# A change to a kernel

A Trainium2 kernel in Tile. Each change is traced through the code before it is run; then its result is given, and at the end why.

## The inputs

From the reference program:

~~~python
kernel_name = 'mk_cond_seq_d4_seqx_r4_8acaa7'
~~~

The reference program's inputs, by name, type and shape:

~~~text
x: float32 [16, 256, 256]
itok_B_0_15: int32 [16]
itok_B_34_63: int32 [16]
fside_Bx16xSxS_0: float32 [16, 16, 256, 256]
itok_B_0_2: int32 [16]
condB_dt: float32 [16]
mask_Bx1xSxS_bk0: bool [16, 1, 256, 256]
L0_cond_down_W: float32 [64, 256]
L0_cond_down_b: float32 [64]
L0_cond_up_W: float32 [256, 64]
L0_cond_up_b: float32 [256]
L0_cond_expert_W: float32 [16, 64, 64]
L0_cond_expert_b: float32 [16, 64]
L0_cond_domain_emb: float32 [16, 64]
L0_cond_ln_gamma: float32 [256]
L0_cond_ln_beta: float32 [256]
L1_cond_W_ada: float32 [256, 512]
L1_cond_b_ada: float32 [512]
L1_cond_Wq: float32 [256, 256]
L1_cond_bq: float32 [256]
L1_cond_Wk: float32 [256, 256]
L1_cond_bk: float32 [256]
L1_cond_Wv: float32 [256, 256]
L1_cond_bv: float32 [256]
L1_cond_Wo: float32 [256, 256]
L1_cond_bo: float32 [256]
L1_cond_W1: float32 [256, 1024]
L1_cond_b1: float32 [1024]
L1_cond_W2: float32 [1024, 256]
L1_cond_b2: float32 [256]
L1_cond_g2: float32 [256]
L1_cond_beta2: float32 [256]
L2_cond_w1_nr: float32 [256, 256]
L2_cond_b1_nr: float32 [256]
L2_cond_w2_nr: float32 [256, 256]
L2_cond_b2_nr: float32 [256]
L2_cond_w1_tsr: float32 [256, 256]
L2_cond_b1_tsr: float32 [256]
L2_cond_w2_tsr: float32 [256, 256]
L2_cond_b2_tsr: float32 [256]
L2_cond_w1_sr: float32 [256, 512]
L2_cond_b1_sr: float32 [512]
L2_cond_w2_sr: float32 [512, 256]
L2_cond_b2_sr: float32 [256]
L2_cond_w3_sr: float32 [256, 256]
L2_cond_b3_sr: float32 [256]
L2_cond_gamma: float32 [256]
L2_cond_beta: float32 [256]
L3_cond_A_grid: float32 [2, 256, 256]
L3_cond_B_grid: float32 [3, 256, 256]
~~~

## The kernel

This version passes the check below. Parts that the changes do not touch are left out, as marked.

~~~python
import math
from contextlib import ExitStack
import numpy as np
import concourse.bass as bass
import concourse.tile as tile
from concourse import mybir
from concourse._compat import with_exitstack
from concourse.masks import make_identity
F32 = mybir.dt.float32
F32R = mybir.dt.float32r
BF16 = mybir.dt.bfloat16
I32 = mybir.dt.int32
# ... lines 13 to 16 left out
P = 128
B, S, D = 16, 256, 256
NC = S // P
E, A = 16, 64
H, HD = 16, 16
HB = 4
F = 1024
NF = F // P
EPS = 1e-5
# ... lines 26 to 45 left out
def _columns():
    half = D // 2
# ... lines 48 to 59 left out
for _name, _n in (
# ... lines 61 to 70 left out
    ("beta2", NC),
    ("b1_sr", NC),
    ("b2_sr", NC),
    ("b1_branch", 3 * NC),
):
    COLUMN[_name] = (COLUMNS, COLUMNS + _n)
    COLUMNS += _n
SHIFTS = []
# ... lines 79 to 85 stand in the diff
        self.table = None
    def add(self, gen, at, per):
        self.chains.append([gen, (self.after, 1), at, 1.0 / per, None, False])
    def take(self):
        at = min(self.free_at)
        n = self.free_at.index(at)
        self.after = max(self.after, at)
        self.free_at[n] = math.inf
# ... lines 94 to 96 left out
    def use(self, engine, cost, after=0.0):
        end = max(self.clock[engine], self.after, after) + cost
        self.clock[engine] = end
        return end + self.LAG[engine]
    def pe(self, cost, after=0.0):
        self.spent += cost
        return self.use("PE", cost, after)
    def dve(self, cost, after=0.0):
        return self.use("DVE", cost, after)
    def act(self, cost, after=0.0, table=None):
        if table and table != self.table:
            self.table = table
            cost += 1.3
        return self.use("ACT", cost, after)
    def pool(self, cost, after=0.0):
        return self.use("POOL", cost, after)
    def dma(self, cost, after=0.0, queue="SP", issue=0.85):
        issued = self.use(queue, issue, after)
        begin = max(self.clock["DMA"], issued)
        self.clock["DMA"] = begin + cost
        return begin + cost + self.LAG["DMA"]
    def start(self, chain):
        at, n = chain[1]
        return max(at, self.clock["PE"], self.bank(n) if n else 0.0)
    def run(self, shifts=()):
        shifts = list(shifts)
        while self.chains:
            while shifts and shifts[0][0] <= self.clock["PE"]:
                _, name, by = shifts.pop(0)
# ... lines 126 to 130 left out
            now = self.clock["PE"] + 0.05
# ... lines 132 to 136 left out
            self.after, self.spent = max(c[1][0], self.clock["PE"] if not ready else 0.0), 0.0
# ... lines 138 to 148 left out
def chain_kernel(ctx: ExitStack, tc: tile.TileContext, t: dict, out: bass.AP):
# ... lines 150 to 152 left out
    flow = Flow(BANKS)
    const = ctx.enter_context(tc.tile_pool(name="const", bufs=1))
    pp = ctx.enter_context(tc.tile_pool(name="ps", bufs=1, space=PSUM))
    def fixed(name, shape, dtype=F32, pool=const):
        return pool.tile(shape, dtype, name=name, tag=name)
    def load(name, src, shape, dtype=F32, engine=None, pool=const):
        got = fixed(name, shape, dtype, pool)
        (engine or nc.scalar).dma_start(out=got, in_=src)
# ... lines 161 to 166 left out
    def misc(name, shape):
        numbers[name] = n = flow.take()
        return pp.tile(shape, F32, name=name, tag=f"m{n}")
    def free(name, at):
        flow.free_at[numbers.pop(name)] = at
        return at
    SIDES = 3
    xp = ctx.enter_context(tc.tile_pool(name="xp", bufs=2))
    side = ctx.enter_context(tc.tile_pool(name="side", bufs=SIDES))
    vas = [fixed(f"c_va{i}", [P, NC, H // 2, 4, HD]) for i in range(2)]
    for va in vas[::-1]:
        nc.vector.memset(va, 0.0)
    def idle(*columns):
# ... lines 180 to 182 left out
        ps = misc(name, [P, NC * S])
        for n in columns:
            nc.tensor.matmul(ps[:, :n], zeros[:, :P], zeros[:, P : P + n], start=True, stop=True)
        free(name, flow.clock["PE"])
# ... lines 187 to 193 left out
    bq, bk, b1, ln2_g, ln2_b, b1_sr, b2_sr, b_ada = (
        columns(n) for n in ("bq", "bk", "b1", "g2", "beta2", "b1_sr", "b2_sr", "b_ada")
    )
    xs, xts, arrives, freed = {}, {}, {}, {}
    def load_turned(p):
        arrives["t", p] = flow.dma(1.5, freed.get("t", 0.0)) if p else 0.0
        xts[p] = xp.tile([P, 2, NC, S], F32, name=f"xt{p}", tag="xt", bufs=1)
        for i in range(2):
            nc.sync.dma_start(out=xts[p][:, i], in_=t["x_t"][2 * p + i])
    def load_x(b):
        arrives["x", b] = flow.dma(0.8, freed.get(("x", b - 3), 0.0)) if b > 1 else 0.0
        xs[b] = xp.tile([P, NC, D], F32, name=f"x{b}", tag="x", bufs=3)
        nc.sync.dma_start(out=xs[b], in_=t["x"][b])
    load_turned(0)
    load_x(0)
    up = load("up", t["up"], [2 * A, D])
    e_rows = load("e_rows", t["expert_rows"], [E + 2, 2 * A])
    wp = ctx.enter_context(tc.tile_pool(name="wp", bufs=2))
    hp = ctx.enter_context(tc.tile_pool(name="hp", bufs=4))
    w_ada = wp.tile([P, NC, 2 * D], F32, name="w_ada", tag="d_w", bufs=1)
    smalls = hp.tile([P, NC * S], F32, name="smalls", tag="d_ln", bufs=1)
# ... lines 215 to 220 left out
    ident = fixed("ident", [P, P])
# ... lines 222 to 224 left out
    inv_sqrt = fixed("inv_sqrt", [P, NC])
# ... lines 226 to 249 left out
    def load_side(m, after=0.0):
# ... lines 251 to 260 left out
    for i, part in enumerate((64.0, 32.0, 4.0)):
# ... lines 262 to 277 left out
    of = ang.unsqueeze(1).to_broadcast([P, 2, B])
    for part in _two_pi_parts():
        nc.vector.scalar_tensor_tensor(red, turns, -part, of, ALU.mult, ALU.add)
        of = red
# ... lines 282 to 286 left out
        nc.scalar.activation(th, emb, AF.Tanh, scale=0.5)
# ... lines 288 to 293 left out
    for part in (slice(4 * D, 5 * D), slice(0, 4 * D)):
# ... lines 295 to 302 left out
    def load_mask(b):
        m8s[b] = wp.tile([P, NC, S], U8, name=f"m8_{b}", tag="m8", bufs=1)
        nc.sync.dma_start(out=m8s[b], in_=t["mask"][b])
        m8_at[b] = flow.dma(0.3) if b else 0.0
    def spread_mask(b):
        negs[b] = wp.tile([P, NC, S], BF16, name=f"neg{b}", tag="neg", bufs=2)
        nc.gpsimd.tensor_scalar(negs[b], m8s.pop(b), MASKED, None, ALU.mult)
        neg_at[b] = flow.pool(1.6)
# ... lines 311 to 314 left out
    def later(name, src, shape, cost):
        return fixed(name, shape), src, cost
    load_side(1)
    wo = load("wo", chunked(t["Wo"]), [P, NC, D], engine=nc.sync)
    load_side(2)
    WEIGHTS = [
        later("w1", chunked(t["W1"]), [P, NC, F], 2.8),
        later("rows_b", rows(t["rows_b"]), [P, 3 * D + B + 24], 1.2),
        later("w2", chunked(t["W2"]), [P, NF, D], 3.1),
        later("w_sr", chunked(t["w_sr"]), [P, 6, D], 2.4),
        later("grids", chunked(t["grids"]), [P, NC, 7 * S], 4.8),
    ]
    w1, rows_b, w2, w_sr, grids = (got for got, *_ in WEIGHTS)
    b2, ln3_g, ln3_b = (rows_b[:, i * D : (i + 1) * D] for i in range(3))
    dt = rows_b[:, 3 * D : 3 * D + B]
    q_g = fixed("q_g", [P, NC, S])
    w1_sr, w2_sr = w_sr[:, :NC, :], w_sr[:, NC:, :]
    a0_g, p_g, b0_g, b1_g, w_g, g_m, h_m = (grids[:, :, i * S : (i + 1) * S] for i in range(7))
    def take_stats(name, src, after, hurry=False):
        mv = xp.tile([P, NC, 2], F32, name=f"mv{name}", tag="mv", bufs=12)
        for c in range(NC):
            st = xp.tile([P, 6], F32, name=f"st{name}_{c}", tag="st", bufs=4)
            nc.vector.bn_stats(st, src[:, c, :])
            nc.vector.bn_aggr(mv[:, c, :], st)
        at = flow.dve(1.06, after)
        rs = xp.tile([P, NC], F32, name=f"rs{name}", tag="rs", bufs=12)
        if hurry:
            nc.vector.tensor_scalar(rs, mv[:, :, 1], EPS, None, ALU.add)
            at = flow.dve(0.2)
        else:
            nc.gpsimd.tensor_scalar(rs, mv[:, :, 1], EPS, None, ALU.add)
            at = flow.pool(0.3, at)
        nc.gpsimd.tensor_tensor(rs, rs, inv_sqrt, ALU.pow)
        return (mv, rs, name), flow.pool(0.75, at)
    def normalized(dst, src, stat, first=False):
        mv, rs, name = stat
        if first or max(flow.clock["DVE"], flow.clock["POOL"]) <= flow.clock["ACT"] + 0.3:
            for c in range(NC):
                nc.vector.tensor_scalar(
                    dst[:, c, :], src[:, c, :], mv[:, c, 0:1], rs[:, c : c + 1], ALU.subtract, ALU.mult
                )
            return flow.dve(0.65, flow.clock["POOL"])
        nb = xp.tile([P, NC], F32, name=f"nb{name}", tag="nb", bufs=4)
        nc.vector.scalar_tensor_tensor(nb, mv[:, :, 0], -1.0, rs, ALU.mult, ALU.mult)
        at = flow.dve(0.2, flow.clock["POOL"])
        for c in range(NC):
            nc.scalar.activation(
                dst[:, c, :], src[:, c, :], AF.Identity, bias=nb[:, c : c + 1], scale=rs[:, c : c + 1]
            )
        return flow.act(0.97, at)
    def normalized_affine(dst, src, stat, gamma, beta, tmp, hurry=False):
        if hurry:
            mv, rs, _ = stat
            for c in range(NC):
                nc.vector.scalar_tensor_tensor(
                    tmp[:, c, :], src[:, c, :], mv[:, c, 0:1], gamma, ALU.subtract, ALU.mult
                )
                nc.vector.scalar_tensor_tensor(
                    dst[:, c, :], tmp[:, c, :], rs[:, c : c + 1], beta, ALU.mult, ALU.add
                )
            return flow.dve(2.1)
        at = normalized(tmp, src, stat)
        both = [P, NC, D]
        nc.gpsimd.tensor_tensor(tmp, tmp, gamma.unsqueeze(1).to_broadcast(both), ALU.mult)
        nc.gpsimd.tensor_tensor(dst, tmp, beta.unsqueeze(1).to_broadcast(both), ALU.add)
        return flow.pool(2.7, at)
    def transposed(ps, src):
        for k in range(NC):
            for c in range(NC):
                nc.tensor.transpose(
                    ps[:, k, c * P : (c + 1) * P], src[:, c, k * P : (k + 1) * P], ident
                )
        return flow.pe(0.47)
    def taken_up(dst, ps, after):
        if flow.clock["DVE"] + 0.6 <= flow.clock["ACT"] + 0.56:
            nc.vector.tensor_copy(dst, ps)
            return flow.dve(0.6, after)
        nc.scalar.copy(dst, ps)
        return flow.act(0.56, after)
    e_add = fixed("e_add", [2 * A, B // 2])
    ada = fixed("ada", [P, 4, B])
    done = set()
    ready, ys, stats2, lns, hts, stats3, biases = {}, {}, {}, {}, {}, {}, {}
    def expert_bias():
        ps_b = misc("ps_b", [2 * A, B // 2])
# ... lines 400 to 404 left out
        return free("ps_b", flow.dve(0.2, flow.pe(0.5)))
    ps_a = {}
    def condition():
        ps_a[0] = misc("ps_a", [P, 4, B])
# ... lines 409 to 418 left out
    def conditioned():
        nc.vector.tensor_tensor(ada, ps_a.pop(0), b_ada.unsqueeze(2).to_broadcast([P, 4, B]), ALU.add)
        nc.vector.tensor_scalar(ada[:, :2, :], ada[:, :2, :], 1.0, None, ALU.add)
        free("ps_a", flow.dve(0.35))
    def add_mask(m):
        both = [P, HB, NC * S]
        nc.gpsimd.dma_start(
            out=sides[m].rearrange("p (h c) k -> p h (c k)", h=HB),
            in_=negs[m // 4].rearrange("p c k -> p (c k)").unsqueeze(1).to_broadcast(both),
            accum_op=ALU.add,
        )
        return flow.dma(5.2, side_at[m], "POOL", 1.38)
    adapted, summed = {}, {}
    def biased(b):
        x = xs[b]
# ... lines 434 to 439 stand in the diff
            yield arrives.get(("t", p), 0.0)
            parts = [slice(i * A, (i + 1) * A) for i in range(2)]
            w, xt = e_ws.pop(p), xts.pop(p)
            ps_h = misc(f"p_h{p}", [2 * A, S])
            freed["t"] = flow.clock["PE"] + 1.3
            for k in range(NC):
                for i in range(2):
                    nc.tensor.matmul(
                        ps_h[parts[i]], w_down[:, k, :], xt[:, i, k, :], start=k == 0, stop=k == NC - 1
                    )
            h1 = xp.tile([2 * A, S], F32, name=f"a_h1{p}", tag="a_h1", bufs=1)
            nc.scalar.activation(h1, ps_h, AF.Gelu, bias=columns("down_b"))
            at = free(f"p_h{p}", flow.act(0.47, flow.pe(1.0), "gelu"))
            if p == 0:
                nc.scalar.dma_start(out=w_ada, in_=chunked(t["W_ada"]))
                nc.scalar.dma_start(out=w_qkv, in_=chunked(t["W_qkv"]))
# ... lines 456 to 461 stand in the diff
                timestep()
                idle(512)
            ps_e = misc(f"p_e{p}", [2 * A, S])
            for i in range(2):
                nc.tensor.matmul(ps_e[parts[i]], w[parts[i]], h1[parts[i]], start=True, stop=True)
            h2 = xp.tile([2 * A, S], F32, name=f"a_h2{p}", tag="a_h2", bufs=1)
            for part in (slice(0, 2 * A),) if p else parts:
                nc.vector.tensor_scalar(h2[part], ps_e[part], e_add[part, p : p + 1], None, ALU.add)
            at = free(f"p_e{p}", flow.dve(0.4, flow.pe(0.58)))
            if p and 2 * p + 2 < B:
                load_turned(p + 1)
                load_expert(p + 1)
            if p:
# ... lines 475 to 481 stand in the diff
                if True:
                    nc.tensor.matmul(
                        ps_u[i][:, c, :], h2[parts[i], c * P : (c + 1) * P], up[parts[i]], start=True, stop=True
                    )
            at = flow.pe(1.0)
            for b in (2 * p, 2 * p + 1):
                if b == 1:
                    yield lambda: ("normal", 0) in done
                x = xs[b]
                nc.vector.tensor_tensor(x, ps_u[b % 2], x, ALU.add)
                adapted[b] = free(f"p_u{b}", flow.dve(0.7, max(at, summed[b])))
                done.add(("adapt", b))
                yield 0.0, 0
    def prepare():
        for b in range(B):
            yield lambda: ("adapt", b) in done
            x, at = xs.pop(b), adapted.pop(b)
# ... lines 499 to 505 left out
            stat, at = take_stats(f"0_{b}", x, at, b == 0)
# ... lines 507 to 512 left out
            tmp = xp.tile([P, NC, D], F32, name=f"b_tmp{b}", tag="b_tmp", bufs=1)
            at = normalized_affine(x, x, stat, ln0_g, ln0_b, tmp, b == 0)
            yield at, 0
            stat, at = take_stats(f"1_{b}", x, at, b == 0)
            freed["x", b] = at + 1.0
            if b == 0:
                conditioned()
                masked.update((m, 0.0) for m in range(4))
            yield at, 0
            if b > 1:
                yield lambda: ("turned", b - 2) in done
# ... lines 524 to 531 stand in the diff
                choose()
                flow.dve(2.2)
                done.add("chosen")
    stacks, first = {}, []
    def stack(b, m, halves, at):
        if (b, m) > (1, 0):
            yield lambda: ("scores", 4 * (b - 1) + 2 * m + 1) in done
        got = wp.tile([P, 2, 3, S], F32R, name=f"c_st{b}_{m}", tag="c_st")
        for e in range(2):
            for r, to, of in ((0, slice(0, 3), slice(0, 3)), (1, slice(1, 3), slice(1, 3)), (1, 0, 3)):
                nc.sync.dma_start(out=got[r::2, e, to].bitcast(F32), in_=halves[e::2, of].bitcast(F32))
                landed = flow.dma((0.5, 0.35, 0.2)[r + (to == 0)], at)
# ... lines 544 to 546 left out
    def project():
        for b in range(B):
            yield lambda: ("normal", b) in done
            ln, at = lns.pop(b)
# ... lines 551 to 553 left out
            ps_t = misc(f"c_t{b}", [P, NC, S])
            at = transposed(ps_t, ln)
            yield at, 0, True
            done.add(("turned", b))
            x_t = wp.tile([P, NC, S], F32, name=f"c_xt{b}", tag="c_xt", bufs=3)
            for k in range(NC):
                nc.scalar.activation(
                    x_t[:, k, :],
                    ps_t[:, k, :],
                    AF.Identity,
                    bias=ada[:, 2 + k, b : b + 1],
                    scale=ada[:, k, b : b + 1],
                )
            yield free(f"c_t{b}", flow.act(0.9, at))
            def through(w, name):
                ps = misc(f"{name}{b}", [P, NC, S])
                for m in range(NC):
                    for k in range(NC):
                        nc.tensor.matmul(
                            ps[:, m, :],
                            w[:, k, m * P : (m + 1) * P],
                            x_t[:, k, :],
# ... lines 576 to 578 left out
                return ps, flow.pe(1.79)
# ... lines 580 to 583 left out
            if b == 0:
                whole = wp.tile([P, 2, 3, S], F32, name="c_qk", tag="c_st").rearrange("p a n q -> p (a n) q")
                qz, k_t = whole[:, :4].rearrange("p (e m) q -> p e m q", m=NC), whole[:, 4:6]
# ... lines 587 to 590 left out
                for m in range(NC):
                    nc.scalar.activation(
                        qz[:, 1, m, :],
                        ps_q[:, m, :],
                        AF.Identity,
                        bias=bqz[:, m : m + 1],
                        scale=columns("odd"),
                    )
                free(f"c_q{b}", flow.act(0.9, flow.dve(0.91, at)))
# ... lines 600 to 604 left out
                for m in range(NC):
                    nc.scalar.activation(k_t[:, m, :], ps_k[:, m, :], AF.Identity, bias=bk[:, m : m + 1])
                free(f"c_k{b}", flow.act(0.73, at))
                first.extend((qz, k_t))
            else:
                halves = [wp.tile([P, 4, S], F32R, name=f"c_qk{b}_{m}", tag="c_qk") for m in range(NC)]
                for name, w, bias, high, low in (("c_q", wq, bq_s, 0, 3), ("c_k", wk, bk, 1, 2)):
# ... lines 612 to 614 left out
                    for m in range(NC):
                        nc.scalar.activation(
                            halves[m][:, high, :], ps_q[:, m, :], AF.Identity, bias=bias[:, m : m + 1]
# ... lines 618 to 620 left out
                    for m in range(NC):
                        nc.vector.scalar_tensor_tensor(
                            halves[m][:, low, :],
                            ps_q[:, m, :],
                            bias[:, m : m + 1],
                            halves[m][:, high, :].bitcast(F32),
                            ALU.add,
                            ALU.subtract,
                        )
                    at = free(f"{name}{b}", flow.dve(0.9, at))
                    yield 0.0
                for m in range(NC):
                    flow.add(stack(b, m, halves[m], at), -9.0, 1e9)
            va = vas[b % 2]
            sums = wp.tile([P, NC, H], F32, name=f"c_sum{b}", tag="c_sum")
            ready[b] = x_t, va, sums
# ... lines 637 to 640 left out
            ps_v = misc(f"c_v{b}", [P, NC, D])
            for c in range(NC):
                for k in range(NC):
                    nc.tensor.matmul(
                        ps_v[:, c, :],
                        x_t[:, k, c * P : (c + 1) * P],
# ... lines 647 to 659 left out
            at = free(f"c_v{b}", flow.dve(0.67, at))
# ... lines 661 to 676 left out
    def weigh():
        at = 0.0
        for m, (b, half, par) in enumerate(QUADS):
# ... lines 680 to 686 left out
            ps = []
# ... lines 688 to 730 left out
            for i in range(4):
# ... lines 732 to 736 left out
                for c in range(NC):
                    nc.vector.tensor_tensor_reduce(
# ... lines 739 to 741 left out
                        scale=-1.0,
# ... lines 743 to 748 left out
                    nc.scalar.activation(
# ... lines 750 to 752 left out
                        bias=mx[:, c : c + 1],
                        scale=-1.0,
                        accum_out=sums[:, c, h : h + 1],
                    )
                    out_ = flow.act(0.49, at, "exp")
# ... lines 758 to 808 left out
    def divide(b, half):
        x_t, _, sums = ready[b]
# ... lines 811 to 822 left out
        at = free(f"c_r{b}_{half}", flow.act(0.29))
# ... lines 824 to 834 left out
        ps_o = misc(f"c_o{b}", [P, NC, D])
# ... lines 836 to 854 left out
        at = flow.pe(2.22)
# ... lines 856 to 860 left out
        at = free(f"c_o{b}", flow.dve(0.67, at))
        stat, at = take_stats(f"2_{b}", y, at)
# ... lines 863 to 865 left out
    def enter():
        for b in range(B):
            yield lambda: ("finish", b) in done
            stat, at = stats2.pop(b)
            yield at, 0
            y = ys[b]
            ln = hp.tile([P, NC, D], F32, name=f"d_ln{b}", tag="d_ln", bufs=1)
            yield normalized(ln, y, stat)
            if b > 1:
                yield lambda: ("widen", b - 2) in done
            ps_t = misc(f"d_t{b}", [P, NC, S])
            at = transposed(ps_t, ln)
            yield at, 0, True
            h_t = hp.tile([P, NC, S], F32, name=f"d_ht{b}", tag="d_ht", bufs=2)
            for k in range(NC):
                nc.scalar.activation(
                    h_t[:, k, :], ps_t[:, k, :], AF.Identity, bias=ln2_b[:, k : k + 1], scale=ln2_g[:, k : k + 1]
# ... lines 883 to 886 left out
            hts[b] = h_t, free(f"d_t{b}", flow.act(0.9, at))
            done.add(("enter", b))
    def feed():
        for b in range(B):
            yield lambda: ("enter", b) in done
            h_t, at = hts.pop(b)
# ... lines 893 to 895 left out
            for j in range(NF // 2):
                ps_f = misc(f"d_f{b}_{j}", [P, 2, S])
                z = hp.tile([P, 2, S], F32, name=f"d_z{b}_{j}", tag="d_z", bufs=4)
                for i in range(2):
                    f = 2 * j + i
                    for k in range(NC):
                        nc.tensor.matmul(
                            ps_f[:, i, :],
# ... lines 904 to 912 left out
                on_act = flow.clock["DVE"] > flow.clock["ACT"] + 0.5
                for i in range(2):
                    f = 2 * j + i
                    if on_act:
                        nc.scalar.activation(z[:, i, :], ps_f[:, i, :], AF.Identity, bias=b1[:, f : f + 1])
                    else:
                        nc.vector.tensor_scalar(z[:, i, :], ps_f[:, i, :], b1[:, f : f + 1], None, ALU.add)
                at = (flow.act if on_act else flow.dve)(0.75 if on_act else 0.79, at)
                nc.scalar.activation(ps_f, z, AF.Tanh, scale=0.851)
# ... lines 922 to 924 left out
                nc.vector.scalar_tensor_tensor(z, ps_f, 1.0, z, ALU.add, ALU.mult)
                at = free(f"d_f{b}_{j}", flow.dve(0.62, at))
                yield 0.0
            yield at
            for c in range(NC):
                ps_o = misc(f"d_o{b}_{c}", [P, D])
                for half in range(2):
                    for f in range(half * NF // 2, (half + 1) * NF // 2):
                        nc.tensor.matmul(
                            ps_o,
# ... lines 935 to 941 left out
                nc.vector.scalar_tensor_tensor(y[:, c, :], ps_o, 0.5, y[:, c, :], ALU.mult, ALU.add)
                at = free(f"d_o{b}_{c}", flow.dve(0.34, max(at, biases[b])))
# ... lines 944 to 947 left out
    ones = fixed("ones", [1, P])
    nc.gpsimd.memset(ones, 1.0)
    chosen = {}
    def choose():
        c_row, c_idx = steer("c", tok[:, 2 * B :], 3)
        is_sr = fixed("is_sr", [P, B])
        nc.vector.tensor_scalar(is_sr, c_row, 3.0, None, ALU.is_equal)
        b1_sel = fixed("b1_sel", [P, B, NC])
        is_c = fixed("is_c", [P, 2, B])
# ... lines 957 to 971 left out
    branch = {}
    def load_branch(b, after=0.0):
        ci = nc.sync.value_load(chosen["idx"][0:1, b : b + 1], min_val=0, max_val=4)
        w = wp.tile([P, NC, 2 * D], F32, name=f"d_w{b}", tag="d_w", bufs=1)
# ... lines 976 to 978 left out
        b_out = wp.tile([P, D], F32, name=f"d_bout{b}", tag="d_bout", bufs=1)
        nc.sync.dma_start(
            out=b_out, in_=t["bl_branch"][bass.ds(ci, 1)].rearrange("e n -> (e n)").partition_broadcast(P)
        )
        flow.dma(1.4, after)
        branch[b] = w[:, :, :D], w[:, :, D:], b_out, flow.dma(0.4, after)
    def end():
        def wide(name):
            return hp.tile([P, NC, S], F32, name=name, tag="h", bufs=3)
        for b in range(B):
            yield lambda: ("feed", b) in done
            b1_sel = chosen["b1"]
            y, at = ys.pop(b)
            named = nc.values_load(chosen["idx"][0:1, b : b + 1])
            yield at
            w_in, w_out, b_out, at_w = branch.pop(b)
            ps_t = misc(f"d_t2{b}", [P, NC, S])
# ... lines 996 to 1016 stand in the diff
                            stop=k == NC - 1,
                        )
# ... lines 1019 to 1025 stand in the diff
            at = flow.act(0.75, 0.0, "gelu")
            with tc.If(named == 3):
                hidden(1, w1_sr)
                bent(1)
# ... lines 1030 to 1063 stand in the diff
                load_branch(b + 1, at_w)
            stats3[b] = y, stat, at
            done.add(("branch", b))
# ... lines 1067 to 1073 stand in the diff
                nc.tensor.matmul(ps[:, :n], ident, w_g[:, 0, :n], start=True, stop=True)
            free("awake", flow.clock["PE"])
        def ends(g):
            return g.rearrange("p c (e j) -> p c e j", j=4)[:, :, 0 : S // 4 : S // 4 - 1, :]
        def outer(g):
            return g[:, :, 0 : S : S - 1]
        edge = [P, NC, 2, 4]
        mid, left, right = (slice(i, i + S - 2) for i in (1, 0, 2))
        yield lambda: ("finish", 0) in done
        edge_r, edge_z, edge_t = (fixed(f"edge_{n}", edge) for n in "rzt")
        for dst, grid, i in ((edge_r, p_g, 0), (edge_t, b1_g, 1), (edge_z, w_g, 2)):
            of = rows_b[:, 3 * D + B + 8 * i : 3 * D + B + 8 * i + 8].rearrange("p (e j) -> p e j", j=4)
            nc.gpsimd.tensor_tensor(dst, ends(grid), of.unsqueeze(1).to_broadcast(edge), ALU.mult)
        nc.gpsimd.tensor_tensor(edge_r, edge_r, edge_t, ALU.add)
        nc.gpsimd.tensor_scalar(a0_g, a0_g, -1.0, None, ALU.mult)
        for e, j in ((0, 0), (1, 3)):
            for dst, grid in ((edge_z, a0_g), (edge_r, b1_g)):
                nc.gpsimd.tensor_tensor(dst[:, :, e, j], dst[:, :, e, j], grid[:, :, e * (S - 1)], ALU.add)
        no_dt = fixed("no_dt", [P, B])
# ... lines 1093 to 1095 left out
        nc.gpsimd.tensor_tensor(q_g, b1_g, p_g, ALU.add)
        nc.gpsimd.tensor_tensor(p_g, b1_g, p_g, ALU.subtract)
        flow.pool(2.5)
        yield 0.0, 0
        for g in (p_g, q_g, w_g):
# ... lines 1101 to 1103 left out
        def edges(engine, name, b, f, table, dst):
            prod = hp.tile(edge, F32, name=f"e_{name}e{b}", tag=f"e_{name}e", bufs=1)
            half = hp.tile([P, NC, 2, 2], F32, name=f"e_{name}h{b}", tag=f"e_{name}h", bufs=1)
            engine.tensor_tensor(prod, ends(f), table, ALU.mult)
            engine.tensor_tensor(half, prod[:, :, :, 0:2], prod[:, :, :, 2:4], ALU.add)
            engine.tensor_tensor(outer(dst), half[:, :, :, 0], half[:, :, :, 1], ALU.add)
        def growth(grow, b):
            nc.scalar.activation(grow, b1_g, AF.Identity, bias=1.0, scale=no_dt[:, b : b + 1])
            return grow, flow.act(0.65)
        def along(ps, w, src, start=False, stop=False):
            for c in range(NC):
                rng = slice(c * P, (c + 1) * P)
                nc.tensor.matmul(
                    ps[:, c, :], w[:, c, rng], src[:, c, :], start=start and c == 0, stop=stop and c == NC - 1
                )
        def across(ps, w, src):
            for c in range(NC):
                near, far = slice(0, 32), slice(P - 32, P)
# ... lines 1122 to 1150 stand in the diff
                across(ps, w_, src)
            along(ps, g_m, a0, stop=True)
            return flow.pe(2.93)
        for b in range(B - 2):
            yield lambda: ("branch", b) in done
            y, stat, at = stats3.pop(b)
            yield at, 0
            at = normalized_affine(y, y, stat, ln3_g, ln3_b, wide(f"e_tmp{b}"))
            yield at, 0
            a0, b0, p, q = (wide(f"e_{n}{b}") for n in ("a0", "b0", "p", "q"))
            grow, at_g = growth(wide(f"e_grow{b}"), b)
            w, o = (wide(f"e_{n}{b}") for n in ("w", "o"))
            nc.gpsimd.tensor_tensor(w, y, w_g, ALU.mult)
            nc.gpsimd.tensor_tensor(a0, y, a0_g, ALU.mult)
            flow.pool(2.54, at)
            yield 0.0, 0
            nc.gpsimd.tensor_tensor(a0[:, :, mid], a0[:, :, mid], w[:, :, right], ALU.add)
            nc.gpsimd.tensor_tensor(a0[:, :, mid], a0[:, :, mid], w[:, :, left], ALU.subtract)
            edges(nc.gpsimd, "z", b, y, edge_z, a0)
            flow.pool(3.35)
            yield 0.0, 0
            nc.gpsimd.tensor_tensor(b0, y, b0_g, ALU.mult)
            at_b = flow.pool(1.27)
            yield 0.0, 0
            nc.gpsimd.tensor_tensor(p, y, p_g, ALU.mult)
            nc.gpsimd.tensor_tensor(q, y, q_g, ALU.mult)
            flow.pool(2.54)
            yield 0.0, 0
            nc.gpsimd.tensor_tensor(w[:, :, mid], p[:, :, right], q[:, :, left], ALU.add)
            edges(nc.gpsimd, "r", b, y, edge_r, w)
            flow.pool(1.97)
            yield at_g, 0
            nc.gpsimd.tensor_tensor(o, y, grow, ALU.mult)
            at_r = flow.pool(1.27, at_g)
            yield at_b
# ... lines 1186 to 1192 stand in the diff
        y, stat, at = stats3.pop(b)
        yield at, 2
        tmp, a0, b0, p, q = (wide(f"e_{x}{b}") for x in ("tmp", "a0", "b0", "p", "q"))
        grow, at_g = growth(wide(f"e_grow{b}"), b)
        w, o = (wide(f"e_{x}{b}") for x in ("w", "o"))
        f, ps_w = (misc(f"{x}{b}", [P, NC, S]) for x in ("e_f", "e_pw"))
        at_f = normalized_affine(f, y, stat, ln3_g, ln3_b, tmp, True)
# ... lines 1200 to 1247 stand in the diff
    flow.add(step(), 4.65, 7.0)
    flow.run(SHIFTS)
def _arrays(inputs):
    v = {k: np.asarray(a) for k, a in inputs.items()}
    l0, l1, l2, l3 = (
        {k[len(p) :]: a for k, a in v.items() if k.startswith(p)} for p in (f"L{i}_cond_" for i in range(4))
    )
    def cols(a):
# ... lines 1256 to 1262 left out
    of = _head_columns()
    for n in ("b_ada", "b1", "g2", "beta2"):
        put(n, cols(l1[n]))
    for n in ("bq", "bk"):
        put(n, cols(l1[n][of]))
    put("b1_sr", cols(l2["b1_sr"][D:]))
    put("b2_sr", cols(l2["b2_sr"]))
    put("b1_branch", np.concatenate([cols(a) for a in (l2["b1_nr"], l2["b1_tsr"], l2["b1_sr"][:D])], 1))
    c[:, COLUMN["down_b"][0]] = np.concatenate([l0["down_b"]] * 2)
    eye = np.eye(A, dtype=np.float32)[None]
    none = np.zeros((D, D), np.float32)
# ... lines 1274 to 1276 left out
    arrays = {
        "tokens": np.concatenate([v["itok_B_0_15"], v["itok_B_34_63"], v["itok_B_0_2"]]),
        "x": v["x"].reshape(B, NC, P, D).transpose(0, 2, 1, 3),
        "x_t": v["x"].transpose(0, 2, 1).reshape(B, NC, P, S).transpose(0, 2, 1, 3),
# ... lines 1281 to 1289 left out
        "expert_rows": np.concatenate(
            [np.pad(l0["expert_b"], ((1, 1), (0, 0))), np.pad(l0["domain_emb"], ((1, 1), (0, 0)), "edge")], 1
# ... lines 1292 to 1295 left out
        "W_qkv": np.concatenate([l1["Wq"][:, of], l1["Wk"][:, of], l1["Wv"]], 1),
        "W_branch": np.stack(
            [
                np.concatenate(w, 1)
                for w in (
# ... lines 1301 to 1303 left out
                    (l2["w1_sr"][:, :D], l2["w3_sr"]),
# ... lines 1305 to 1309 left out
        "w_sr": np.concatenate([l2["w1_sr"][:, D:], l2["w2_sr"]]),
# ... lines 1311 to 1313 left out
def kernel(**inputs):
# ... lines 1315 to 1322 left out
    out = nc.dram_tensor("out", (B, S, D), F32, kind="ExternalOutput").ap()
# ... lines 1324 to 1327 left out
~~~

## The check

Each version is built for the chip and then run in the instruction-level simulator with its race detector on. The run must end, and the outputs must be finite and agree with the reference within bounds. A version can fail by a data race, a semaphore race, a deadlock, NaN or inf, wrong values, a read of memory that it has not written, or a refusal by the build. The simulator fills memory that was never written with NaN and refuses most reads of bytes that still belong to an earlier tile. Tile gives a tile its slot at its first write; tiles of one tag take their slots in the order in which the code first writes them, while other ready work may be reordered; a deadlock over slots is found when the kernel is built.

## Change 1, to the kernel above

~~~diff
--- before.py
+++ after.py
@@ -79,7 +79,7 @@
 class Flow:
     LAG = {"PE": 0.28, "DVE": 0.15, "ACT": 0.15, "POOL": 0.15, "SP": 0.0, "DMA": 3.0}
     def __init__(self, banks):
-        self.clock = dict.fromkeys(self.LAG, 4.2) | {"SP": 17.0, "DMA": 23.0}
+        self.clock = dict.fromkeys(self.LAG, 4.2) | {"SP": 15.0, "DMA": 21.0}
         self.chains = []
         self.after = self.spent = 0.0
         self.free_at = [0.0] * banks
@@ -434,6 +434,11 @@
         nc.gpsimd.tensor_tensor(x, x, up_b.unsqueeze(1).to_broadcast([P, NC, D]), ALU.add)
         summed[b] = flow.pool(1.35, arrives["x", b])
         done.add(("x", b))
+    def lift():
+        for b in range(2, B):
+            yield lambda: b in xs
+            yield arrives["x", b], 0, True
+            biased(b)
     def adapt():
         for p in range(B // 2):
             yield lambda: p in e_ws and (p == 0 or ("normal", 1) in done)
@@ -456,6 +461,7 @@
                 expert_bias()
             if p == 0:
                 biased(0)
+                spread_mask(0)
                 biased(1)
             yield at
             if p == 0:
@@ -475,7 +481,6 @@
                 yield lambda: ("x", 2 * p + 1) in done
             yield at, 2
             if p == 0:
-                spread_mask(0)
                 idle(512)
             ps_u = [misc(f"p_u{2 * p + i}", [P, NC, D]) for i in range(2)]
             for c, i in ((c, i) for i in range(2) for c in range(NC)) if p == 0 else ((c, i) for c in range(NC) for i in range(2)):
@@ -524,8 +529,6 @@
             ln = xp.tile([P, NC, D], F32, name=f"c_ln{b}", tag="c_ln", bufs=2)
             lns[b] = ln, normalized(ln, x, stat, b == 0)
             flow.spent += 1.5
-            for n in (b + 2,) if b + 2 < B else ():
-                biased(n)
             done.add(("normal", b))
             if b == 1:
                 yield 0.0, 0
@@ -996,21 +999,40 @@
             at = transposed(ps_t, y)
             yield at, 0, True
             x_t = wide(f"d_xt{b}")
-            at = free(f"d_t2{b}", taken_up(x_t, ps_t, at))
+            last = b == B - 1
+            if last:
+                nc.scalar.copy(x_t[:, 0, :], ps_t[:, 0, :])
+                nc.vector.tensor_copy(x_t[:, 1, :], ps_t[:, 1, :])
+                at = free(f"d_t2{b}", max(flow.act(0.42, at), flow.dve(0.4, at)))
+            else:
+                at = free(f"d_t2{b}", taken_up(x_t, ps_t, at))
+            def apart(name):
+                if last:
+                    return [misc(f"{name}{b}_{i}", [P, S]) for i in range(NC)]
+                whole = misc(f"{name}{b}", [P, NC, S])
+                return [whole[:, i, :] for i in range(NC)]
+            def freed_(name, at):
+                for i in range(NC) if last else ("",):
+                    free(f"{name}{b}_{i}" if last else f"{name}{b}", at)
+                return at
+            if last:
+                ps_o = apart("d_y")
+                for ps in ps_o:
+                    nc.tensor.matmul(ps, ones, b_out[0:1, :], start=True, stop=False)
+                flow.pe(0.87)
             yield max(at, at_w)
-            by_row = b == B - 1
             biases[b] = 0.0
-            if not by_row:
+            if not last:
                 for c in range(NC):
                     nc.gpsimd.tensor_tensor(y[:, c, :], y[:, c, :], b_out, ALU.add)
                     biases[b] = flow.pool(0.7, at_w)
             hid = [wide(f"d_hid{b}_{j}") for j in range(2)]
-            ps_f = misc(f"d_g{b}", [P, 2, S])
+            ps_f = apart("d_g")
             def hidden(j, w):
                 for m in range(NC):
                     for k in range(NC):
                         nc.tensor.matmul(
-                            ps_f[:, m, :],
+                            ps_f[m],
                             w[:, k, m * P : (m + 1) * P],
                             x_t[:, k, :],
                             start=k == 0,
@@ -1019,7 +1041,7 @@
             def bent(j):
                 for m in range(NC):
                     bias = b1_sr[:, m : m + 1] if j else b1_sel[:, b, m : m + 1]
-                    nc.scalar.activation(hid[j][:, m, :], ps_f[:, m, :], AF.Gelu, bias=bias)
+                    nc.scalar.activation(hid[j][:, m, :], ps_f[m], AF.Gelu, bias=bias)
             hidden(0, w_in)
             yield flow.pe(1.79), 0, True
             bent(0)
@@ -1030,34 +1052,35 @@
                 for m in range(NC):
                     for k in range(4):
                         nc.tensor.matmul(
-                            ps_f[:, m, :],
+                            ps_f[m],
                             w2_sr[:, k, m * P : (m + 1) * P],
                             hid[k // 2][:, k % 2, :],
                             start=k == 0,
                             stop=k == 3,
                         )
                 for m in range(NC):
-                    nc.scalar.activation(hid[0][:, m, :], ps_f[:, m, :], AF.Gelu, bias=b2_sr[:, m : m + 1])
+                    nc.scalar.activation(hid[0][:, m, :], ps_f[m], AF.Gelu, bias=b2_sr[:, m : m + 1])
             gl = hid[0]
-            at = free(f"d_g{b}", at + 0.1)
-            yield 0.0 if by_row else at
-            ps_o = misc(f"d_y{b}", [P, NC, D])
-            if by_row:
-                for c in range(NC):
-                    nc.tensor.matmul(ps_o[:, c, :], ones, b_out[0:1, :], start=c == 0, stop=False)
-                flow.pe(0.87)
-            for c in range(NC):
-                for k in range(NC):
-                    nc.tensor.matmul(
-                        ps_o[:, c, :],
-                        gl[:, k, c * P : (c + 1) * P],
-                        w_out[:, k, :],
-                        start=k == 0 and not by_row,
-                        stop=k == NC - 1 and (c == NC - 1 or not by_row),
-                    )
-            at_w = flow.pe(1.79, at)
+            at = freed_("d_g", at + 0.1)
+            yield at - 0.5 if last else at
+            if not last:
+                ps_y = misc(f"d_y{b}", [P, NC, D])
+                ps_o = [ps_y[:, c, :] for c in range(NC)]
+            for c, k in ((0, 0), (1, 0), (0, 1), (1, 1)) if last else ((0, 0), (0, 1), (1, 0), (1, 1)):
+                nc.tensor.matmul(
+                    ps_o[c],
+                    gl[:, k, c * P : (c + 1) * P],
+                    w_out[:, k, :],
+                    start=k == 0 and not last,
+                    stop=k == NC - 1,
+                )
+            at_w = flow.pe(1.79, at - 0.5 if last else at)
+            if last:
+                stats3[b] = y, ps_o, at_w
+                done.add(("branch", b))
+                return
             yield at_w, 0, True
-            nc.vector.tensor_tensor(y, ps_o, y, ALU.add)
+            nc.vector.tensor_tensor(y, ps_y, y, ALU.add)
             at = free(f"d_y{b}", flow.dve(0.66, max(at_w, biases[b])))
             stat, at = take_stats(f"3_{b}", y, at)
             if b + 1 < B:
@@ -1067,7 +1090,6 @@
     def step():
         def wide(name):
             return hp.tile([P, NC, S], F32, name=name, tag="g", bufs=8)
-        last = []
         def awake(*columns):
             ps = misc("awake", [P, NC * S])
             for n in columns:
@@ -1122,29 +1144,20 @@
                 at, of = (near, far) if c else (far, near)
                 rng = slice(c * P + at.start, c * P + at.stop)
                 nc.tensor.matmul(ps[at, c, :], w[of, 1 - c, rng], src[of, 1 - c, :], start=False, stop=False)
-        def grown(b, ps, w, o, part, cost, at):
-            ps, out_ = ps[:, part, :], o[:, part, :]
-            nc.vector.tensor_tensor(ps, ps, w[:, part, :], ALU.add)
+        def grown(b, ps, w, out_, at):
+            nc.vector.tensor_tensor(ps, ps, w, ALU.add)
             nc.vector.scalar_tensor_tensor(out_, ps, dt[:, b : b + 1], out_, ALU.mult, ALU.add)
-            at = flow.dve(cost, at)
+            at = flow.dve(1.42, at)
             nc.scalar.activation(out_, out_, AF.Relu)
-            flow.dma(0.4 if cost < 1 else 0.8, flow.act(0.54, at))
-            nc.sync.dma_start(out=out[b].rearrange("(c p) d -> p c d", p=P)[:, part, :], in_=out_)
+            flow.dma(0.8, flow.act(0.54, at))
+            nc.sync.dma_start(out=out[b].rearrange("(c p) d -> p c d", p=P), in_=out_)
             return at
-        both = slice(0, NC)
         def on_pool(b, y, p, q, w, at):
             nc.gpsimd.tensor_tensor(p, y, p_g, ALU.mult)
             nc.gpsimd.tensor_tensor(q, y, q_g, ALU.mult)
             nc.gpsimd.tensor_tensor(w[:, :, mid], p[:, :, right], q[:, :, left], ALU.add)
             edges(nc.gpsimd, "r", b, y, edge_r, w)
             return flow.pool(4.5, at)
-        def on_dve(b, f, ps_w, a0):
-            nc.vector.tensor_tensor(ps_w, f, w_g, ALU.mult)
-            nc.vector.tensor_tensor(a0, f, a0_g, ALU.mult)
-            nc.vector.tensor_tensor(a0[:, :, mid], a0[:, :, mid], ps_w[:, :, right], ALU.add)
-            nc.vector.tensor_tensor(a0[:, :, mid], a0[:, :, mid], ps_w[:, :, left], ALU.subtract)
-            edges(nc.vector, "z", b, f, edge_z, a0)
-            return flow.dve(3.2)
         def whole(ps, a0, b0):
             along(ps, h_m, b0, start=True)
             for w_, src in ((h_m, b0), (g_m, a0)):
@@ -1186,7 +1199,7 @@
             ps_d = misc(f"e_d{b}", [P, NC, S])
             at = whole(ps_d, a0, b0)
             yield max(at, at_r), 0, True
-            free(f"e_d{b}", grown(b, ps_d, w, o, both, 1.42, max(at, at_r)))
+            free(f"e_d{b}", grown(b, ps_d, w, o, max(at, at_r)))
             done.add(("step", b))
         b = B - 2
         yield lambda: ("branch", b) in done
@@ -1200,48 +1213,107 @@
         nc.scalar.copy(y, f)
         at_y = flow.act(0.6, at_f)
         nc.vector.tensor_tensor(b0, f, b0_g, ALU.mult)
-        flow.dve(0.66)
+        at_b = flow.dve(0.66)
         at_w = on_pool(b, y, p, q, w, at_y)
-        yield 0.0, 0
-        at = on_dve(b, f, ps_w, a0)
-        free(f"e_pw{b}", at)
-        yield at_g, 0
+        yield flow.clock["DVE"], 0
+        nc.vector.tensor_tensor(ps_w, f, w_g, ALU.mult)
+        nc.vector.tensor_tensor(a0, f, a0_g, ALU.mult)
+        flow.dve(1.36)
+        yield flow.clock["DVE"], 0
+        nc.vector.tensor_tensor(a0[:, :, mid], a0[:, :, mid], ps_w[:, :, right], ALU.add)
+        nc.vector.tensor_tensor(a0[:, :, mid], a0[:, :, mid], ps_w[:, :, left], ALU.subtract)
+        flow.dve(1.36)
+        yield flow.clock["DVE"], 0
+        edges(nc.vector, "z", b, f, edge_z, a0)
+        at_a = free(f"e_pw{b}", flow.dve(0.65))
+        yield max(at_g, flow.clock["DVE"]), 0
         nc.vector.tensor_tensor(o, f, grow, ALU.mult)
         at_r = max(at_w, free(f"e_f{b}", flow.dve(0.66, at_g)))
-        yield at
-        yield lambda: ("branch", B - 1) in done
+        yield at_b
         ps_d = misc(f"e_d{b}", [P, NC, S])
-        at = whole(ps_d, a0, b0)
+        along(ps_d, h_m, b0, start=True)
+        across(ps_d, h_m, b0)
+        flow.pe(1.5)
+        yield at_a
+        across(ps_d, g_m, a0)
+        along(ps_d, g_m, a0, stop=True)
+        at = max(flow.pe(1.43), at_r)
+        yield at, 0, True
+        free(f"e_d{b}", grown(b, ps_d, w, o, at))
         n = B - 1
-        y, stat, at_y = stats3.pop(n)
-        f, ps_w, ps_l = (misc(f"{x}{n}", [P, NC, S]) for x in ("e_f", "e_pw", "e_d"))
-        tmp, b0_, a0_, p_, q_, w_ = (wide(f"e_{x}{n}") for x in ("tmp", "b0", "a0", "p", "q", "w"))
-        grow, o_ = (hp.tile([P, NC, S], F32, name=f"e_{x}{n}", tag="h", bufs=3) for x in ("grow", "o"))
-        grow, at_g = growth(grow, n)
-        awake(256, 256, 256, 256)
-        at_f = normalized_affine(f, y, stat, ln3_g, ln3_b, tmp, True)
-        nc.scalar.copy(y, f)
-        at_y = flow.act(0.6, at_f)
-        nc.vector.tensor_tensor(b0_, f, b0_g, ALU.mult)
-        along(ps_l, h_m, b0_, start=True)
-        across(ps_l, h_m, b0_)
-        flow.pe(1.5, flow.dve(0.66, at_f))
-        at_w = on_pool(n, y, p_, q_, w_, at_y)
-        at_l = on_dve(n, f, ps_w, a0_)
-        across(ps_l, g_m, a0_)
-        along(ps_l, g_m, a0_, stop=True)
-        at_l = flow.pe(1.4, at_l)
-        grown(b, ps_d, w, o, both, 1.42, max(at, at_r))
-        nc.vector.tensor_tensor(o_, f, grow, ALU.mult)
-        flow.dve(0.66, at_g)
+        of_dt = dt[:, n : n + 1]
+        ident_dt = wide("e_id")[:, 0, :P]
+        nc.scalar.activation(ident_dt, ident, AF.Identity, scale=of_dt)
+        edge_l = fixed("edge_l", edge)
+        nc.scalar.activation(edge_l, edge_z, AF.Identity, scale=of_dt)
+        yield lambda: ("branch", n) in done
+        y, ps_y, at_y = stats3.pop(n)
+        grow, at_g = growth(hp.tile([P, NC, S], F32, name=f"e_grow{n}", tag="h", bufs=3), n)
+        tmp, b0, a0, p, q, w = (wide(f"e_{x}{n}") for x in ("tmp", "b0", "a0", "p", "q", "w"))
+        o = hp.tile([P, NC, S], F32, name=f"e_o{n}", tag="h", bufs=3)
+        f = misc(f"e_f{n}", [P, NC, S])
+        awake(*[256] * 8)
+        mv = xp.tile([P, NC, 2], F32, name="mv_last", tag="mv", bufs=12)
+        rs = xp.tile([P, NC], F32, name="rs_last", tag="rs", bufs=12)
         for c in range(NC):
-            grown(n, ps_l, w_, o_, slice(c, c + 1), 0.85, max(at_l, at_w))
+            nc.vector.tensor_tensor(y[:, c, :], ps_y[c], y[:, c, :], ALU.add)
+            free(f"d_y{n}_{c}", flow.dve(0.37, at_y - 0.45 + 0.45 * c))
+            st = xp.tile([P, 6], F32, name=f"st_last{c}", tag="st", bufs=4)
+            nc.vector.bn_stats(st, y[:, c, :])
+            nc.vector.bn_aggr(mv[:, c, :], st)
+            at = flow.dve(0.61)
+            nc.gpsimd.tensor_scalar(rs[:, c : c + 1], mv[:, c, 1:2], EPS, None, ALU.add)
+            nc.gpsimd.tensor_tensor(rs[:, c : c + 1], rs[:, c : c + 1], inv_sqrt[:, :1], ALU.pow)
+            at = flow.pool(1.05, at)
+        for c in range(NC):
+            nc.vector.scalar_tensor_tensor(tmp[:, c, :], y[:, c, :], mv[:, c, 0:1], ln3_g, ALU.subtract, ALU.mult)
+            nc.vector.scalar_tensor_tensor(f[:, c, :], tmp[:, c, :], rs[:, c : c + 1], ln3_b, ALU.mult, ALU.add)
+        flow.dve(1.95, at - 0.5)
+        field = wide(f"e_y{n}")
+        nc.scalar.copy(field, f)
+        nc.gpsimd.tensor_tensor(p, field, p_g, ALU.mult)
+        nc.gpsimd.tensor_tensor(q, field, q_g, ALU.mult)
+        nc.gpsimd.tensor_tensor(w[:, :, mid], p[:, :, right], q[:, :, left], ALU.add)
+        edges(nc.gpsimd, "r", n, field, edge_r, w)
+        ps_w = misc(f"e_pw{n}", [P, NC, S])
+        ps_l = [misc(f"e_d{n}_{c}", [P, S]) for c in range(NC)]
+        def along_last(m, src, c, start=False, stop=False):
+            nc.tensor.matmul(ps_l[c], m[:, c, c * P : (c + 1) * P], src[:, c, :], start=start, stop=stop)
+        def across_last(m, src, c):
+            near, far = slice(0, 32), slice(P - 32, P)
+            at, of = (near, far) if c else (far, near)
+            rng = slice(c * P + at.start, c * P + at.stop)
+            nc.tensor.matmul(ps_l[c][at, :], m[of, 1 - c, rng], src[of, 1 - c, :], start=False, stop=False)
+        def scaled(dst, grid):
+            nc.vector.scalar_tensor_tensor(dst, f, of_dt, grid, ALU.mult, ALU.mult)
+        scaled(b0, b0_g)
+        for c in range(NC):
+            along_last(h_m, b0, c, start=True)
+        for c in range(NC):
+            across_last(h_m, b0, c)
+        awake(*[256] * 4)
+        scaled(ps_w, w_g)
+        scaled(a0, a0_g)
+        nc.vector.tensor_tensor(a0[:, :, mid], a0[:, :, mid], ps_w[:, :, right], ALU.add)
+        nc.vector.tensor_tensor(a0[:, :, mid], a0[:, :, mid], ps_w[:, :, left], ALU.subtract)
+        edges(nc.vector, "z", n, f, edge_l, a0)
+        nc.vector.tensor_tensor(o, f, grow, ALU.mult)
+        for c in range(NC):
+            across_last(g_m, a0, c)
+            along_last(g_m, a0, c)
+        for c in range(NC):
+            nc.tensor.matmul(ps_l[c], ident_dt, w[:, c, :], start=False, stop=False)
+            nc.tensor.matmul(ps_l[c], ident, o[:, c, :], start=False, stop=True)
+            nc.scalar.activation(p[:, c, :], ps_l[c], AF.Relu)
+            nc.sync.dma_start(out=out[n].rearrange("(c p) d -> p c d", p=P)[:, c, :], in_=p[:, c, :])
+        flow.act(0.9, flow.pe(2.5, flow.dve(5.1)))
     flow.add(adapt(), -3.31, 1.2)
     flow.add(prepare(), -2.34, 2.25)
     flow.add(project(), -0.45, 5.7)
     flow.add(weigh(), 0, 21.2)
     flow.add(attend(), 0.9, 11.3)
     flow.add(mask(), -9.0, 1e9)
+    flow.add(lift(), -9.0, 1e9)
     flow.add(enter(), -0.18, 0.44)
     flow.add(feed(), 2.55, 13.9)
     flow.add(end(), 3.08, 3.95)
~~~

### Trace

1. Hunks in order.
- `Flow.clock`: model start times; emission order only.
- `lift()`: new chain calling `biased(b)` for b = 2..15; tag "x".
- `spread_mask(0)` moves up between `biased(0)` and `biased(1)`; tags "m8", "neg".
- `biased(n)` removed from `prepare`.
- `end()`, b = 15: split copy of `ps_t`; `ps_o`, `ps_f` become pairs of [P, S] PSUM tiles; the bias matmul moves up; early `return`.
- `step()`: `grown` loses `part`; `on_dve` inlined; b = 14 finishes before 15; 15 is rewritten; tags "g", "h", "mv", "rs", "st", PSUM tags `m{n}`.
- `flow.add(lift(), -9.0, 1e9)`.

2. `lift`. Does the late-bound lambda see the right b? The generator stays suspended while `b in xs` is tested, so yes. Can `prepare` pop `xs[b]` first? It needs ("adapt", b), which follows `("x", 2 * p + 1) in done`, and `lift` adds b in rising order. `arrives["x", b]` is written in `load_x` before `xs[b]`. The later `load_x` calls are in left-out lines. If they waited on ("normal", b) or `freed`, no cycle results, since `lift` waits only on `xs`. `up_b` was already read by `biased(0)`. `spread_mask(0)` pops `m8s[0]`; the `load_mask(0)` call is left out, though `if b else 0.0` marks it as a prologue load.

3. Split copy. `ps_t` is [128, 2, 256] fp32 = 2048 B, one bank. ScalarE reads row 0 and VectorE row 1 of that bank. The Trainium skill, "PSUM — Partial Sum Buffer", states that two readers on different engines in one bank collide even at disjoint columns. Both operands belong to one tile, and Tile serializes a same-bank pair of two engines within a tensor. That ordering removes the collision.

4. Accumulation in `ps_o` for 15. Each [128, 256] tile is padded to its own bank. The bias matmul has `start=True` per bank; `ones` is [1,128], `b_out[0:1, :]` is [1,256]. Between come `ps_f` groups in two other banks, so their starts clear nothing in `ps_o`. The order (0,0),(1,0),(0,1),(1,1) has `start=False` throughout, accumulating on set bits, `stop` at k = 1. Each `ps_o[c]` = bias + both k terms. `b_out` has no GpSimd add when `last`, so the bias counts once.

5. Names and banks. `apart` registers `d_y15_0/1`, `d_g15_0/1`; `freed_` frees `d_g15_0/1`. For b < 15, `i = ""` frees `d_g{b}` once. `step` frees `d_y15_{c}` in its c loop. `BANKS` is left out; PSUM has 8 banks. `take()` with none free would reuse a held tag, so the peak matters. In `end(15)`: `d_t2` is freed, then 4 are taken in one segment. Step 14 may hold `e_f14`, `e_pw14` (2) or `e_d14` (1): peak 6. In step 15: `d_y` 2 + `e_f15` + awake = 4; then `d_y` freed; `e_f`, `e_pw`, two `e_d` = 4, plus awake = 5. The old tail held `e_d14` and three more plus awake = 5. The new peak of 6 fits if `BANKS` is 6 or more; that value is not printed. `feed` is finished by then.

6. Second `awake(*[256] * 4)`. `e_pw15` is taken before it but written after; `take` marks it `inf`, so awake gets another tag. Awake may reuse a `d_y15` tag, whose reader, the VectorE add, comes earlier. Its `start=True` hits another bank than `ps_l`.

7. Tag "h", 3 slots, in first-write order: `d_xt15`, `d_hid15_0`, `d_hid15_1` (inside the `If`), `e_grow15`, `e_o15`. `e_grow15` is emitted after ("branch", 15), when all readers of `d_xt15` and `gl` are emitted; it needs one release that depends only on earlier instructions. `e_o15` likewise. No cycle arises.

8. Tag "g", 8 slots. Step 14 writes grow, tmp, b0, p, q, w, a0, o: eight tiles, with tmp dead after `normalized_affine`, and all dead after `grown(14)` and its store. Step 15 then writes `e_id`, tmp, field, p, q, w, b0, a0: eight. Must all fit at once? `e_id` lives to the end; tmp dies when `f` is done. At most 8 are live, equal to `bufs=8`. Each slot from step 14 is released by instructions emitted earlier. `e_id` on ScalarE waits for a step-14 slot, all of whose readers precede it in emission. The count closes with one spare.

9. `ident_dt` is `[:, 0, :P]` of `e_id`, written by the activation and read only in that range. `edge_l` is [P,2,2,4], written whole from `edge_z`, which GpSimd set up after ("finish", 0). A `[P,1]` scale pointer `dt[:, 15:16]` is legal; `rows_b` is partition-broadcast, so every partition holds the same dt.

10. LayerNorm 15. Per c: `y += ps_y[c]` (one PSUM input), `bn_stats`, `bn_aggr`, then `rs[:, c]` on GpSimd in SBUF with `inv_sqrt[:, :1]`, a column of the tile used as exponent for both chunks. `f[:, c]` = (y − mean)·gamma·rs + beta, written as fp32 to PSUM. `field` is an SBUF copy, so GpSimd never touches PSUM. `edges(gpsimd)` writes `outer(w)`, columns 0 and 255; `mid` covers 1..254, so w is fully written before the matmul reads it.

11. PSUM inputs on VectorE. `scaled(ps_w, w_g)`: input `f` in PSUM, `grid` in SBUF, pointer in SBUF, output in another bank. The `a0` updates read `ps_w` alone from PSUM. No instruction has two PSUM tensor inputs.

12. Arithmetic. Old: out = relu(o + dt·(H b0 + G a0 + w)). New: b0 = dt·f·b0_g; a0 mid = dt·(f·a0_g + w_right − w_left); a0 edges come from `edge_l` = dt·`edge_z`, overwriting columns 0 and 255. `ident_dt` is diagonal dt, so its matmul adds dt·w; `ident` adds o. The sum matches by linearity.

13. `ps_l` flags. `along_last(h_m, b0, c, start=True)` writes all 128 partitions × 256 columns in its own bank, setting all bits. `across_last` for c = 0 writes partitions 96..127 from source partitions 0..31; for c = 1, partitions 0..31 from 96..127; same slices as `across`. These are row-tiled writes into a bank shared with full matmuls. For c = 0 and c = 1 back to back, different row tiles now go to different banks, which removes the shared-bank case. The neighbour `along_last(g_m, a0, c)` uses all rows, overlapping the row group. One `stop` closes each bank.

14. Output. Relu writes `p[:, c, :]` after GpSimd's read of p; Tile orders that write. The DMA stores [128,256] to chunk c of `out[15]`. Step 14 keeps the sequence h along, h across, g across, g along of `whole`, with `ps_d` held over a yield; other chains use other banks.

15. Weighing. No certain fault was found. Possible ones, by rank: a slot deadlock from the new emission order (`lift`, six live banks, unprinted `BANKS`), then a bank conflict at the split copy. The riskiest new access is the paired read of `ps_t`, closed by both reads being on the one tile `misc(f"d_t2{b}", [P, NC, S])`. The version is expected to pass.

Verdict before the run: it passes the check (chance of passing: 70 in 100).

### Result

The version passed the check.

## Why change 1 passed

A near version deadlocked:

~~~text
DeadlockException: Deadlock detected!
Tile d_hid15_1_10959 (needed by I-10968, BassTileConditionalBlock from kernel.py::1049) is waiting for a slot of tag 'h' of pool 'hp' (bufs=3); all of that tag's slots are held by d_hid15_0_10958, d_xt15_10951, e_grow15_10932.
If the tiles on a line above must be live at the same time, raise bufs= for their tag or give some of them another tag.
  line 1396, in kernel: with tile.TileContext(nc) as tc:
~~~

From that version to this one:

~~~diff
--- before.py
+++ after.py
@@ -1247,7 +1247,7 @@
         edge_l = fixed("edge_l", edge)
         nc.scalar.activation(edge_l, edge_z, AF.Identity, scale=of_dt)
-        grow, at_g = growth(hp.tile([P, NC, S], F32, name=f"e_grow{n}", tag="h", bufs=3), n)
         yield lambda: ("branch", n) in done
         y, ps_y, at_y = stats3.pop(n)
+        grow, at_g = growth(hp.tile([P, NC, S], F32, name=f"e_grow{n}", tag="h", bufs=3), n)
         tmp, b0, a0, p, q, w = (wide(f"e_{x}{n}") for x in ("tmp", "b0", "a0", "p", "q", "w"))
         o = hp.tile([P, NC, S], F32, name=f"e_o{n}", tag="h", bufs=3)
~~~

The tightest place was tag "h" of pool `hp`, `bufs=3`. In `end()` for b = 15, `d_xt15`, `d_hid15_0` and `d_hid15_1` must be live together at the `tc.If(named == 3)` block: it reads `x_t`, writes `hid[1]`, and reads and rewrites `hid[0]`. That fills all three slots.

The deciding rule comes from the check's description: a tile takes its slot at its first write, and tiles of one tag are first written in code order. The message gives the count.

The near version called `growth(hp.tile(..., name=f"e_grow{n}", tag="h", bufs=3), n)` above `yield lambda: ("branch", n) in done`. `e_grow15` then took a slot early, and its reader `nc.vector.tensor_tensor(o, f, grow, ALU.mult)` needs `f`, which needs `ps_y`, which needs `gl` from the block. The message shows the held slots: `d_hid15_1_10959` waits while `d_hid15_0_10958`, `d_xt15_10951` and `e_grow15_10932` hold the three slots.

This version writes `e_grow15` after that yield. ("branch", 15) is added only after the block and the `ps_o` matmuls are emitted, so `e_grow15` is fourth in order and waits on a release that depends on earlier instructions alone. The pass is from the simulator; the chip was not run.

The trace in hindsight. Step 7 decided it: `e_grow15` comes after ("branch", 15), fourth on tag "h". Step 15 ranked a slot deadlock first, but from `lift` and the banks, and named the split copy as the riskiest access; the near run points to tag "h". Step 1's "emission order only" is too narrow: `flow.clock` also picks engines, as in `on_act` and `taken_up`, and `flow.take()` picks PSUM tags from the model's times.

Step 8, "At most 8 are live": tmp's last read produces `f`, which field copies, so at most 7 of step 15's tiles are live together; that is the one spare, which its "equal to `bufs=8`" contradicts.

Step 5, "The old tail held `e_d14` and three more plus awake = 5": the removed yield sat before the `e_d14` take, and `e_f14`, `e_pw14` were already freed, so 5 stands; the peak of 6 rested on the unprinted `BANKS`. Its "4 are taken in one segment" is false: `yield max(at, at_w)` stands between `apart("d_y")` and `apart("d_g")`, though all four are held together afterwards, so the count of 4 stands. Step 2 rested on left-out `load_x` and `load_mask(0)` calls, steps 9 and 10 on unprinted `rows` and `inv_sqrt` fills. The pass settles these for the simulator.

To carry over. To carry over, when a tile borrows a tag whose `bufs` another chain fills at once (here three "h" tiles at a `tc.If` block), check that its first write is emitted after that chain's last such tile and waits on a release that depends on earlier instructions alone, or that its readers depend on that chain neither by data nor by the order of their engine.
